# A change to a kernel

A Trainium2 kernel in raw Bass for eight cores. Each change is traced through the code before it is run; then its result is given, and at the end why.

## The inputs

The reference program's inputs, by name, type and shape, before any split over the cores:

~~~text
L0_attn_x: float32 [2, 4096, 4096]
L0_attn_Wq: float32 [4096, 4096]
L0_attn_Wk: float32 [128, 4096]
L0_attn_Wv: float32 [128, 4096]
L0_attn_Wo: float32 [4096, 4096]
L0_ffn_base_W: float32 [4096, 4096]
L0_ffn_router_W: float32 [8, 4096]
L0_ffn_lora_A: float32 [8, 4096, 16]
L0_ffn_lora_B: float32 [8, 16, 4096]
~~~

## The kernel

This version passes the check below. Parts that the changes do not touch are left out, as marked.

~~~python
import contextlib
import math
import numpy as np
import concourse.bass as bass
import concourse.mybir as mybir
from concourse.bass_utils import run_bass_kernel_spmd
F32 = mybir.dt.float32
BF16 = mybir.dt.bfloat16
AF = mybir.ActivationFunctionType
ALU = mybir.AluOpType
AX = mybir.AxisListType
D = 4096
DH = 128
H = 32
TOWN = 1024
TEXT = 1536
NT = 8
NTX = 12
KT = 32
OC = 512
NSLAB = D // OC
EPS = 1e-5
SCALE = 1.0 / float(np.sqrt(DH))
NCORES = 8
ORDER = [2, 3, 4, 5, 6, 7, 8, 9, 0, 1, 10, 11]
NSTEP = 4 * H
FILL_STEPS = 122
NFILL = 56 * KT
LAST = [(6, 0), (6, 1), (6, 2), (7, 0), (7, 1), (7, 2), (6, 3), (7, 3), (6, 4), (7, 4), (6, 5), (7, 5), (6, 6), (7, 6), (6, 7), (7, 7)]
def place(n):
    if n < 112:
        return n // 8, n % 8
    return 8 + LAST[n - 112][0], LAST[n - 112][1]
def _rope_cache(S=4096, Dh=DH, base=10000.0):
    inv_freq = 1.0 / base ** (np.arange(0, Dh, 2, dtype=np.float32) / Dh)
    t = np.arange(S, dtype=np.float32)
    f = np.outer(t, inv_freq)
    cos = np.zeros((S, Dh), dtype=np.float32)
    sin = np.zeros((S, Dh), dtype=np.float32)
    cos[:, 0::2] = np.cos(f); cos[:, 1::2] = np.cos(f)
    sin[:, 0::2] = np.sin(f); sin[:, 1::2] = np.sin(f)
    return cos, sin
def q_unit(U):
    if U < 8:
        return U % 4, U // 4
    return U // 2, U % 2
def q_index(h, half):
    return half * 4 + h if h < 4 else 2 * h + half
def fill_upto(s):
    return min(NFILL, (NFILL * (s + 1) + FILL_STEPS - 1) // FILL_STEPS)
def rope_counts():
    before, after = [], []
# ... lines 53 to 61 left out
def build_program():
    nc = bass.Bass("TRN2", target_bir_lowering=False)
    def din(name, shape, dt=F32):
        return nc.dram_tensor(name, list(shape), dt, kind="ExternalInput").ap()
    x_ext = din("x_ext", (NTX, 4, 128, 1024))
    x_own = din("x_own", (NT, 2, 128, 2048))
    wq_l = din("wq_l", (H, 128, KT, DH))
# ... lines 69 to 74 left out
    sinS = din("sinS", (DH, TOWN))
    ck_l = din("ck_l", (NTX, 128, 2 * DH))
    kb_in = din("kb_in", (128, 2))
    alpha_in = din("alpha_in", (128, 4, 2, 2))
    identity = din("identity", (128, 128))
    out_hbm = nc.dram_tensor("out", [NT, 4, 128, 1024], F32, kind="ExternalOutput").ap()
    z_dram = nc.dram_tensor("z_scratch", [NT, 4, 128, 1024], BF16, kind="Internal").ap()
    xb_dram = nc.dram_tensor("xb_scratch", [NT, 2, 128, 2048], BF16, kind="Internal").ap()
    BASE = 16384 + 64
    RA = BASE
    RB = RA + 65536
    RING = RB + 65536
    MISC = RING + 7 * 8192
    def sb(name, shape, dt, off):
        return nc.alloc_sbuf_tensor_at(name, list(shape), dt, offset=off)
# ... lines 90 to 102 left out
    ve8 = sb("ve8", (128, NT), F32, MISC + 1152)
    M1 = MISC + 1216
    warm = sb("warm", (128, 2), F32, M1 + 22848)
    xst = [sb(f"xst_{i}", (128, D), F32, (RA, RA + 16384, RA + 32768, RB + 32768)[i]) for i in range(4)]
    wkv = sb("wkv", (128, KT, 2 * DH), BF16, RA + 49152)
    attn_T = sb("attn_T", (128, NT, H, 128), BF16, RA)
    ln2T = sb("ln2T", (128, NT, KT, 128), BF16, RA)
    ln1T = [sb(f"ln1T_{i}", (128, KT, 512), BF16, RB + 32768 * i) for i in range(2)]
    proj = sb("proj", (128, NT, D), BF16, RB)
    wq = [sb(f"wq_{i}", (128, KT, DH), BF16, RING + 8192 * i) for i in range(4)]
    R4 = RING + 4 * 8192
    cos_s = sb("cos_s", (128, TOWN), F32, R4)
    sin_s = sb("sin_s", (128, TOWN), F32, R4 + 4096)
    qT = [sb(f"qT_{i}", (128, TOWN), BF16, R4 + 8192 + 2048 * i) for i in range(5)]
    km1 = [sb(f"km1_{i}", (128, DH), BF16, R4 + 16384 + 512 * i) for i in range(2)]
    km2 = [sb(f"km2_{i}", (128, DH), BF16, R4 + 16384 + 256 + 512 * i) for i in range(2)]
    rt1 = [sb(f"rt1_{i}", (128, 512), BF16, R4 + 18432 + 2048 * i) for i in range(2)]
    rt2 = [sb(f"rt2_{i}", (128, 512), BF16, R4 + 18432 + 1024 + 2048 * i) for i in range(2)]
    ck = [sb(f"ck_{i}", (128, 2 * DH), F32, R4 + 22528 + 1024 * i) for i in range(2)]
    piece = [sb(f"piece_{i}", (128, 8, OC), BF16, RING + 8192 * i) for i in range(7)]
    ostage = [sb(f"ostage_{i}", (128, 1024), F32, RA + 4096 * i) for i in range(2 * NT)]
    krT = sb("krT", (128, TEXT), BF16, M1)
    v_sb = sb("v_sb", (128, NTX, DH + 1), BF16, M1 + 3072)
    xt = sb("xt", (128, D), BF16, M1 + 6176)
    hT = sb("hT", (128, KT, 128), BF16, M1 + 14368)
    sig = [sb(f"sig_{i}", (128, 6, 256), BF16, M1 + 6176 + 3072 * i) for i in range(3)]
    blk = [sb(f"blk_{i}", (128, 4, NT, 32), BF16, M1 + 15392 + 2048 * i) for i in range(2)]
    U0 = M1 + 19488
    sm_s = [sb(f"sm_s{i}", (128, 2, 2), F32, U0 + 128 * i) for i in range(2)]
    sm_r = [sb(f"sm_r{i}", (128, 2, 2), F32, U0 + 32 + 128 * i) for i in range(2)]
    sm_u = [sb(f"sm_u{i}", (128, 2, 2), F32, U0 + 64 + 128 * i) for i in range(2)]
    sm_m = [sb(f"sm_m{i}", (128, 2), F32, U0 + 96 + 128 * i) for i in range(2)]
    b1 = [sb(f"b1_{i}", (128, DH), F32, U0 + 256 + 512 * i) for i in range(2)]
    bl = [sb(f"bl_{i}", (128, 2, DH), BF16, U0 + 2304 + 512 * i) for i in range(2)]
    b2 = [sb(f"b2_{i}", (128, DH), F32, U0 + 1280 + 512 * i) for i in range(2)]
    bnp = sb("bnp", (128, NT, 8, 6), F32, M1)
    mx8 = [sb(f"mx8_{i}", (128, 8), F32, M1 + 1536 + 32 * i) for i in range(2)]
    nm1 = [sb(f"nm1_{i}", (128, 1), F32, M1 + 1600 + 32 * i) for i in range(2)]
    e8 = [sb(f"e8_{i}", (128, 8), F32, M1 + 1664 + 32 * i) for i in range(2)]
    g8 = sb("g8", (128, 8), F32, M1 + 1728)
    gs = sb("gs", (128, 1), F32, M1 + 1760)
    rgs = sb("rgs", (128, 1), F32, M1 + 1792)
    w8 = sb("w8", (128, 8), F32, M1 + 1824)
    midg = sb("midg", (128, 128), BF16, M1 + 1856)
    cfin = [sb(f"cfin_{i}", (128, 1), F32, M1 + 2112 + 32 * i) for i in range(2)]
    r2s = sb("r2s", (128, NT), F32, M1 + 2176)
    ar_s = sb("ar_s", (128, KT, 136), BF16, M1 + 2272)
    midgT = sb("midgT", (128, NT, 128), BF16, M1 + 10976)
    bsl = [sb(f"bsl_{i}", (128, OC), BF16, M1 + 13024 + 1024 * i) for i in range(2)]
    xb = [sb(f"xb_{i}", (128, 2048), BF16, M1 + 15072 + 4096 * i) for i in range(2)]
    zst = [sb(f"zst_{i}", (128, 1024), BF16, M1 + 15072 + 2048 * i) for i in range(4)]
    zre = [sb(f"zre_{i}", (128, D), BF16, RA + 8192 * i) for i in range(NT - 3)]
    piece_x = sb("piece_x", (128, 8, OC), BF16, M1 + 2272)
    rope_before, rope_after, rope_done = rope_counts()
    assert rope_done == 4 * 56
    with contextlib.ExitStack() as es:
        ps_all = es.enter_context(nc.psum_tensor("ps_all", [128, 4096], F32))
        ps = [ps_all[:, 512 * i:512 * (i + 1)] for i in range(8)]
        psT = [p.bitcast(BF16) for p in ps]
        GB = [ps[6], ps[7], ps[0], ps[1]]
        def sem(name):
            return nc.alloc_semaphore(name=name)
        s_x = [[sem(f"s_x{i}_{j}") for j in range(4)] for i in range(4)]
        s_const, s_rot, s_id, s_one = sem("s_const"), sem("s_rot"), sem("s_id"), sem("s_one")
        s_ck = [sem("s_ck0"), sem("s_ck1")]
        s_wkv = [sem(f"s_wkv{i}") for i in range(4)]
        s_wq = [sem(f"s_wq{i}") for i in range(4)]
        s_bn, s_mv, s_ve = sem("s_bn"), sem("s_mv"), sem("s_ve")
        s_ln, s_rs, s_nmr = sem("s_ln"), sem("s_rs"), sem("s_nmr")
        s_apa, s_apv = sem("s_apa"), sem("s_apv")
        s_tp, s_tpe = sem("s_tp"), sem("s_tpe")
        s_kv, s_kr, s_vev, s_ktp, s_kte = sem("s_kv"), sem("s_kr"), sem("s_vev"), sem("s_ktp"), sem("s_kte")
        s_q, s_qr, s_qt = sem("s_q"), sem("s_qr"), sem("s_qt")
        s_sc, s_sig, s_av = sem("s_sc"), sem("s_sig"), sem("s_av")
        s_sum, s_rc, s_u, s_um = sem("s_sum"), sem("s_rc"), sem("s_u"), sem("s_um")
        s_b1, s_b2, s_bl = sem("s_b1"), sem("s_b2"), sem("s_bl")
        s_at = [sem("s_at0"), sem("s_at1")]
        s_w = [sem(f"s_w{i}") for i in range(7)]
        s_pc, s_g, s_ev, s_st = sem("s_pc"), sem("s_g"), sem("s_ev"), sem("s_st")
        s_ar = sem("s_ar")
        s_bsl = [sem("s_bsl0"), sem("s_bsl1")]
        s_xbd = sem("s_xbd")
        s_xb = [sem("s_xb0"), sem("s_xb1")]
        s_mv1, s_ve1, s_ln1, s_rs1, s_bi1 = sem("s_mv1"), sem("s_ve1"), sem("s_ln1"), sem("s_rs1"), sem("s_bi1")
        s_nmx, s_mx = sem("s_nmx"), sem("s_mx")
        s_tn, s_z, s_zb, s_mv2, s_v2, s_ln2, s_rs2 = sem("s_tn"), sem("s_z"), sem("s_zb"), sem("s_mv2"), sem("s_v2"), sem("s_ln2"), sem("s_rs2")
        s_sp0 = [sem(f"s_sp0_{i}") for i in range(NT)]
        s_sp1 = sem("s_sp1")
        s_lp, s_lpe = sem("s_lp"), sem("s_lpe")
        s_r, s_ga, s_ex, s_gv, s_mg, s_mt, s_mte = sem("s_r"), sem("s_ga"), sem("s_ex"), sem("s_gv"), sem("s_mg"), sem("s_mt"), sem("s_mte")
        s_fmv, s_fve, s_fln, s_frs, s_fc = sem("s_fmv"), sem("s_fve"), sem("s_fln"), sem("s_frs"), sem("s_fc")
        s_fo, s_add = sem("s_fo"), sem("s_add")
        s_zl = [sem(f"s_zl{i}") for i in range(4)]
        s_os = [[sem(f"s_os{t}_{k}") for k in range(2)] for t in range(NT)]
        s_wx, s_warm = sem("s_wx"), sem("s_warm")
        s_tr, s_mxp = sem("s_tr"), sem("s_mxp")
        s_zr = [sem(f"s_zr{i}") for i in range(NT - 3)]
        def ln1T_tile(k0, k1, i):
            if i < 8:
                return ln1T[i // 4][:, k0:k1, (i % 4) * 128:(i % 4 + 1) * 128]
            return hT[:, k0:k1, :]
        def x_slot(i):
            return i if i < 4 else (i - 4) % 3
        def x_use(i):
            return 1 if i < 4 else (i - 4) // 3 + 2
        def stage(t, k):
            if k < 2:
                return ostage[2 * t + k]
            return ostage[2 * max(t - 1, 0) + k - 2]
        def slot_uses(g):
            return 16 * (g // 7 + 1)
        with nc.Block() as block:
            @block.sync
            def _(sync):
                def load_x(i):
                    for q in range(4):
                        sync.dma_start(out=xst[x_slot(i)][:, 1024 * q:1024 * q + 1024], in_=x_ext[ORDER[i], q]).then_inc(s_x[x_slot(i)][q], 16)
                load_x(0)
                load_x(1)
                sync.dma_start(out=ck[0][:, :], in_=ck_l[0]).then_inc(s_ck[0], 16)
                sync.dma_start(out=ck[1][:, :], in_=ck_l[1]).then_inc(s_ck[1], 16)
                load_x(2)
                load_x(3)
                sync.dma_start(out=kb[:, :], in_=kb_in[:, :]).then_inc(s_const, 16)
                sync.dma_start(out=alpha[:, :, :, :], in_=alpha_in[:, :, :, :]).then_inc(s_const, 16)
                for i in range(4, NTX):
                    before = i - 4 if i < 7 else i - 3
                    sync.wait_ge(s_apa, 2 * before + 2)
                    sync.wait_ge(s_apv, 2 * before + 2)
                    load_x(i)
                    if i == 4:
                        sync.dma_start(out=cos_s[:, :], in_=cosT[:, :]).then_inc(s_rot, 16)
                        sync.dma_start(out=sin_s[:, :], in_=sinS[:, :]).then_inc(s_rot, 16)
                sync.wait_ge(s_mx, NT)
                for a in range(4):
                    for i in range(4):
                        sync.dma_start(out=mx8t[32 * a:32 * a + 32, 2 * i:2 * i + 2], in_=mx8n[32 * i:32 * i + 32, 2 * a:2 * a + 2]).then_inc(s_mxp, 16)
                for h in range(H):
                    sync.wait_ge(s_tr, 4 * (h + 1))
                    for i in range(4 if h < H - 1 else 2):
                        for j in range(4):
                            sync.dma_start(out=attn_T[32 * j:32 * j + 32, 2 * i:2 * i + 2, h, :], in_=blk[h & 1][32 * i:32 * i + 32, j, :, :].rearrange("p (u t) c -> p u (t c)", u=2)).then_inc(s_at[h & 1], 16)
                def load_xb(t, hf):
                    if t >= 1:
                        sync.wait_ge(s_z, 2 * (t - 1) + hf + 1)
                    sync.dma_start(out=xb[hf][:, :], in_=xb_dram[t, hf]).then_inc(s_xb[hf], 16)
                def spill(t, hf):
                    sync.wait_ge(s_z, 2 * t + hf + 1)
                    sync.dma_start(out=z_dram[t, 2 * hf:2 * hf + 2].rearrange("q p c -> p q c"), in_=proj[:, t, 2048 * hf:2048 * hf + 2048].rearrange("p (q c) -> p q c", q=2)).then_inc(s_sp1 if hf else s_sp0[t], 16)
                sync.wait_ge(s_xbd, 32 * NT)
                sync.wait_ge(s_g, 48)
                load_xb(0, 0)
                load_xb(0, 1)
                for t in range(NT):
                    for hf in range(2):
                        if t + 1 < NT:
                            load_xb(t + 1, hf)
                        spill(t, hf)
                for t in range(NT):
                    for k in range(4):
                        sync.wait_ge(s_add, 4 * t + k + 1)
                        sync.dma_start(out=out_hbm[t, k], in_=stage(t, k)[:, :]).then_inc(s_os[t][k // 2], 16)
                for t in range(NT):
                    for k in range(2):
                        sync.wait_ge(s_os[t][k], 32)
            @block.gpsimd
            def _(gpsimd):
                gpsimd.dma_start(out=identB[:, :], in_=identity[:, :]).then_inc(s_id, 16)
                gpsimd.memset(v_sb[:, :, DH:DH + 1], 1.0).then_inc(s_one, 1)
                gpsimd.wait_ge(s_x[2][1], 16)
                for p in range(4):
                    gpsimd.dma_start(out=wkv[:, 8 * p:8 * p + 8, :], in_=wkv_l[p]).then_inc(s_wkv[p], 16)
                for h in range(H):
                    if h < 4:
                        i = 3 + h
                        gpsimd.wait_ge(s_x[x_slot(i)][3], 16 * x_use(i))
                    else:
                        gpsimd.wait_ge(s_q, q_index(h - 4, 1) + 1)
                    gpsimd.dma_start(out=wq[h & 3][:, :, :], in_=wq_l[h]).then_inc(s_wq[h & 3], 16)
                    if 8 <= h < 24:
                        t, hf = (h - 8) // 2, h % 2
                        gpsimd.dma_start(out=xb_dram[t, hf], in_=x_own[t, hf]).then_inc(s_xbd, 16)
                def load_piece(g):
                    if g < 4:
                        gpsimd.wait_ge(s_q, q_index(28 + g, 1) + 1)
                    elif g < 7:
                        gpsimd.wait_ge(s_qt, 64)
                        if g > 4:
                            gpsimd.wait_ge(s_sc, 3 * NSTEP)
                    else:
                        s, pc = (g - 7) // 4, (g - 7) % 4
                        if pc < 3:
                            gpsimd.wait_ge(s_pc, 3 * s + pc + 1)
                        else:
                            gpsimd.wait_ge(s_g, 8 * (s + 1))
                    src = wo_l[g // 4, g % 4] if g < 32 else base_l[(g - 32) // 4, g % 4]
                    gpsimd.dma_start(out=piece[g % 7][:, :, :], in_=src).then_inc(s_w[g % 7], 16)
                for g in range(63):
                    if 36 <= g < 39:
                        gpsimd.wait_ge(s_g, 65 + 2 * (g - 36))
                    load_piece(g)
                    if g == 48:
                        gpsimd.wait_ge(s_r, NT)
                        gpsimd.dma_start(out=piece_x[:, :, :], in_=base_l[7, 3]).then_inc(s_wx, 16)
                    if g == 7:
                        gpsimd.wait_ge(s_av, 2 * NSTEP)
                        gpsimd.dma_start(out=ar_s[:, :, :], in_=ar_l[:, :, :]).then_inc(s_ar, 16)
                    if g >= 32 and g % 4 == 2:
                        s = (g - 32) // 4
                        if s >= 2:
                            gpsimd.wait_ge(s_g, 64 + 8 * (s - 1))
                        gpsimd.dma_start(out=bsl[s & 1][:, :], in_=b_l[s]).then_inc(s_bsl[s & 1], 16)
                for t in range(NT):
                    gpsimd.wait_ge(s_sp0[t], 16)
                gpsimd.wait_ge(s_sp1, 16 * NT)
                for t in range(3):
                    for k in range(4):
                        if t >= 1:
                            gpsimd.wait_ge(s_add, 4 * (t - 1) + k + 1)
                        gpsimd.dma_start(out=zst[k][:, :], in_=z_dram[t, k]).then_inc(s_zl[k], 16)
                for t in range(3, NT):
                    for k in range(2):
                        gpsimd.wait_ge(s_os[t - 2][k], 32)
                    gpsimd.dma_start(out=zre[t - 3][:, :].rearrange("p (q c) -> p q c", q=4), in_=z_dram[t].rearrange("q p c -> p q c")).then_inc(s_zr[t - 3], 16)
            @block.tensor
            def _(tensor):
                def transposes(i, g):
                    G = 4 * i + g
                    tensor.wait_ge(s_apv if g % 2 else s_apa, 2 * i + g // 2 + 1)
                    if G >= 2:
                        tensor.wait_ge(s_tpe, G - 1)
                    for k in range(8):
                        mm = tensor.transpose(psT[G & 1][:, k * 128:(k + 1) * 128], xt[:, (8 * g + k) * 128:(8 * g + k + 1) * 128], identB[:, :])
                    mm.then_inc(s_tp, 1)
                def q_matmul(U, k):
                    h, half = q_unit(U)
                    if k == 0:
                        tensor.wait_ge(s_wq[h & 3], 16 * (h // 4 + 1))
                        if U >= 2:
                            tensor.wait_ge(s_qr, U - 1)
                    mm = tensor.matmul(ps[6 + (U & 1)][:, :], wq[h & 3][:, k, :], ln1T[half][:, k, :], start=(k == 0), stop=(k == KT - 1))
                    if k == KT - 1:
                        mm.then_inc(s_q, 1)
                def kv_matmul(i, k):
                    if k == 0:
                        tensor.wait_ge(s_tpe, 4 * i + 4)
                        if i >= 2:
                            tensor.wait_ge(s_vev, i - 1)
                    if i == 0 and k % 8 == 0:
                        tensor.wait_ge(s_wkv[k // 8], 16)
                    mm = tensor.matmul(ps[2 + (i & 1)][:, 0:256], ln1T_tile(k, k + 1, i)[:, 0, :], wkv[:, k, :], start=(k == 0), stop=(k == KT - 1))
                    if k == KT - 1:
                        mm.then_inc(s_kv, 1)
                def kv(i):
                    for k in range(KT):
                        kv_matmul(i, k)
                def tile_with_query(i, U):
                    for k in range(KT):
                        if k in (0, 16):
                            transposes(i, k // 8)
                            transposes(i, k // 8 + 1)
                        q_matmul(U, k)
                def tile_with_kv(i):
                    for k in range(KT):
                        if k in (0, 16):
                            transposes(i, k // 8)
                            transposes(i, k // 8 + 1)
                        kv_matmul(i - 1, k)
                def k_transpose(i):
                    tensor.wait_ge(s_kr, 2 * i + 2)
                    if i >= 1:
                        tensor.wait_ge(s_kte, i)
                    tensor.matmul(ps[5][:, 0:128], km1[i & 1][:, :], identB[:, :], start=True, stop=False)
                    tensor.matmul(ps[5][:, 0:128], km2[i & 1][:, :], identB[:, :], start=False, stop=True).then_inc(s_ktp, 1)
                def score_unit(s, u):
                    h, c = s // 4, s % 4
                    if u == 0:
                        tensor.wait_ge(s_qt, q_index(h, c // 2) + 1)
                        if s < 4:
                            tensor.wait_ge(s_kte, 12 if c == 3 else 10)
                    if s >= 1:
                        tensor.wait_ge(s_sig, 3 * (s - 1) + u + 1)
                    for jj in range(2):
                        j = 2 * u + jj
                        mm = tensor.matmul(ps[u][:, jj * 256:(jj + 1) * 256], krT[:, 256 * c + 128 * j:256 * c + 128 * j + 128], qT[h % 5][:, 256 * c:256 * c + 256], start=True, stop=True)
                    mm.then_inc(s_sc, 1)
                def weighted(s):
                    h, c = s // 4, s % 4
                    if s == 0:
                        tensor.wait_ge(s_one, 1)
                        tensor.wait_ge(s_kte, NTX)
                        tensor.wait_ge(s_vev, NTX)
                    tensor.wait_ge(s_sig, 3 * s + 3)
                    for qh in range(2):
                        if s >= 1:
                            tensor.wait_ge(s_bl, 2 * (s - 1) + qh + 1)
                        for part in range(3):
                            for jj in range(2):
                                j = 2 * part + jj
                                mm = tensor.matmul(ps[4 + qh][:, 130 * part:130 * part + 129], sig[s % 3][:, j, qh * 128:(qh + 1) * 128], v_sb[:, 2 * c + j, :], start=(jj == 0), stop=(jj == 1))
                        mm.then_inc(s_av, 1)
                def group_matmul(n, k):
                    s, t = place(n)
                    g = 4 * s + k // 8
                    weights = piece_x if g == 63 else piece[g % 7]
                    if t == 0 and k % 8 == 0:
                        if g == 63:
                            tensor.wait_ge(s_wx, 16)
                        else:
                            tensor.wait_ge(s_w[g % 7], slot_uses(g))
                    if k == 0 and n >= 4:
                        tensor.wait_ge(s_ev, n - 3)
                    src = attn_T if n < 64 else ln2T
                    mm = tensor.matmul(GB[n % 4][:, :], src[:, t, k, :], weights[:, k % 8, :], start=(k == 0), stop=(n < 64 and k == KT - 1))
                    if t == 7 and k in (7, 15, 23):
                        mm.then_inc(s_pc, 1)
                    if n < 64 and k == KT - 1:
                        mm.then_inc(s_g, 1)
                def rider(n):
                    s, t = place(n)
                    s -= 8
                    if t == 0:
                        tensor.wait_ge(s_bsl[s & 1], 16 * (s // 2 + 1))
                    tensor.matmul(GB[n % 4][:, :], midgT[:, t, :], bsl[s & 1][:, :], start=False, stop=True).then_inc(s_g, 1)
# ... lines 427 to 450 left out
                k_transpose(6)
                for i in range(8, NTX):
                    tile_with_query(i, i - 4)
                    kv(i)
                    k_transpose(i - 1)
                tensor.wait_ge(s_vev, NTX - 1)
                for u in range(3):
                    score_unit(0, u)
                k_transpose(NTX - 1)
                early = 0
                for s in range(NSTEP):
                    m = fill_upto(s - 1) if s >= 1 else 0
                    end = fill_upto(s)
                    for u in range(3):
                        if 0 < s < NSTEP - 1:
                            score_unit(s + 1, u)
                        stop = min(end, m + 5) if u < 2 else end
                        while m < stop:
                            q_matmul(8 + m // KT, m % KT)
                            m += 1
                        if s == 0:
                            score_unit(1, u)
                    if s >= FILL_STEPS:
                        for _ in range(10):
                            if early % 30 == 0:
                                tensor.wait_ge(s_qr, 63 + early // 30)
                            if early == 0:
                                tensor.wait_ge(s_at[0], 256 * 14)
                                tensor.wait_ge(s_at[1], 256 * 14)
                            if early == 28:
                                tensor.wait_ge(s_at[0], 256 * 15)
                                tensor.wait_ge(s_at[1], 256 * 15)
                            group_matmul(early // 30, early % 30)
                            early += 1
                    weighted(s)
                tensor.wait_ge(s_sig, 3 * NSTEP)
                for n in (2, 3):
                    for k in range(30):
                        group_matmul(n, k)
                tensor.wait_ge(s_at[0], 256 * 16)
                for n in range(4):
                    group_matmul(n, 30)
                tensor.wait_ge(s_at[1], 256 * 16)
                for n in range(4):
                    group_matmul(n, 31)
                def ln2_transposes(t, g):
                    G = 4 * t + g
                    tensor.wait_ge(s_z, 2 * t + g // 2 + 1)
                    if G >= 2:
                        tensor.wait_ge(s_lpe, G - 1)
                    for k in range(8):
                        mm = tensor.transpose(psT[2 + (G & 1)][:, k * 128:(k + 1) * 128], proj[:, t, (8 * g + k) * 128:(8 * g + k + 1) * 128], identB[:, :])
                    mm.then_inc(s_lp, 1)
                def last_three(n):
                    for k0 in range(0, KT, 8):
                        for m in range(n, n + 3):
                            for k in range(k0, k0 + 8):
                                group_matmul(m, k)
                                if m >= 64 and k == KT - 1:
                                    rider(m)
                for k in range(KT):
                    group_matmul(4, k)
                last_three(5)
                for n in range(8, 56, 8):
                    for m in range(n, n + 5):
                        for k in range(KT):
                            group_matmul(m, k)
                    last_three(n + 5)
                for n in range(56, 64):
                    for k in range(KT):
                        if n >= 60 and k in (0, 16):
                            ln2_transposes(n - 60, k // 8)
                            ln2_transposes(n - 60, k // 8 + 1)
                        group_matmul(n, k)
                def router(t):
                    if t == 0:
                        tensor.wait_ge(s_ar, 16)
                    if t >= 2:
                        tensor.wait_ge(s_mte, t - 1)
                    tensor.wait_ge(s_lpe, 4 * t + 4)
                    for k in range(KT):
                        mm = tensor.matmul(ps[4 + (t & 1)][:, 0:136], ln2T[:, t, k, :], ar_s[:, k, :], start=(k == 0), stop=(k == KT - 1))
                    mm.then_inc(s_r, 1)
                def mid_transpose(t):
                    tensor.wait_ge(s_mg, t + 1)
                    tensor.matmul(ps[4 + (t & 1)][:, 256:384], midg[:, :], identB[:, :], start=True, stop=True).then_inc(s_mt, 1)
                def base_first(t):
                    for k in range(KT):
                        if t < 4 and k in (0, 16):
                            ln2_transposes(t + 4, k // 8)
                            ln2_transposes(t + 4, k // 8 + 1)
                        group_matmul(64 + t, k)
                        if k == 23:
                            mid_transpose(t)
                    tensor.wait_ge(s_mte, t + 1)
                    rider(64 + t)
# ... lines 547 to 553 left out
                for n in range(72, 112, 8):
                    for m in range(n, n + 5):
                        for k in range(KT):
                            group_matmul(m, k)
                        rider(m)
                    last_three(n + 5)
                for n in range(112, 128):
                    for k in range(KT):
                        group_matmul(n, k)
                    rider(n)
            @block.vector
            def _(vector):
                def stats_half(i, hf):
                    p = i & 1
                    if i >= 2 and hf == 0:
                        vector.wait_ge(s_nmr, i - 1)
                    for j in range(4 * hf, 4 * hf + 4):
                        if j % 2 == 0:
                            vector.wait_ge(s_x[x_slot(i)][j // 2], 16 * x_use(i))
                        op = vector.bn_stats(bnA[p][:, j, :], xst[x_slot(i)][:, j * 512:(j + 1) * 512])
                    if hf == 1:
                        op.then_inc(s_bn, 1)
                def stats_end(i):
                    p = i & 1
                    vector.wait_ge(s_bn, i + 1)
                    vector.bn_aggr(mv[p][:, :], bnA[p][:, :, :]).then_inc(s_mv, 1)
                    vector.wait_ge(s_mv, i + 1)
                    vector.tensor_scalar(ve[p][:, :], mv[p][:, 1:2], EPS, None, ALU.add)
                    vector.tensor_scalar(nm[p][:, :], mv[p][:, 0:1], -1.0, None, ALU.mult).then_inc(s_ve, 1)
                    if i < NT:
                        vector.tensor_scalar(mx8n[:, 2 * (i % 4) + i // 4:2 * (i % 4) + i // 4 + 1], mv[p][:, 0:1], 1.0, None, ALU.mult).then_inc(s_mx, 1)
                def k_rope(i):
                    p = i & 1
                    kbank = ps[2 + (i & 1)]
                    vector.wait_ge(s_kv, i + 1)
                    vector.wait_ge(s_ck[p], 16 * (i // 2 + 1))
                    if i >= 2:
                        vector.wait_ge(s_ktp, i - 1)
                    vector.tensor_mul(km1[p][:, :], kbank[:, 0:128], ck[p][:, 0:128]).then_inc(s_kr, 1)
                    vector.tensor_mul(km2[p][:, 0:64], kbank[:, 64:128], ck[p][:, 128:192])
                    vector.tensor_mul(km2[p][:, 64:128], kbank[:, 0:64], ck[p][:, 192:256]).then_inc(s_kr, 1)
                def rope_op(U, o):
                    h, half = q_unit(U)
                    p = U & 1
                    bank = ps[6 + p]
                    cols = slice(512 * half, 512 * half + 512)
                    if o == 0:
                        vector.wait_ge(s_q, U + 1)
                        if U == 0:
                            vector.wait_ge(s_rot, 32)
                        if U >= 2:
                            vector.wait_ge(s_qt, U - 1)
                        vector.tensor_mul(rt1[p][:, :], bank[:, :], cos_s[:, cols])
                    elif o == 1:
                        vector.tensor_mul(rt2[p][0:64, :], bank[64:128, :], sin_s[64:128, cols])
                    elif o == 2:
                        vector.tensor_mul(rt2[p][64:128, :], bank[0:64, :], sin_s[0:64, cols]).then_inc(s_qr, 1)
                    else:
                        vector.wait_ge(s_qr, U + 1)
                        if h >= 5:
                            vector.wait_ge(s_sc, 12 * (h - 4))
                        vector.tensor_add(qT[h % 5][:, cols], rt1[p][:, :], rt2[p][:, :]).then_inc(s_qt, 1)
                def stats(i):
                    stats_half(i, 0)
                    stats_half(i, 1)
                    stats_end(i)
                def normalize(i):
                    p = i & 1
                    vector.wait_ge(s_nmr, i + 1)
                    for q in (1, 3):
                        if i >= 1:
                            vector.wait_ge(s_tp, 4 * (i - 1) + q + 1)
                        vector.tensor_scalar(xt[:, 1024 * q:1024 * q + 1024], xst[x_slot(i)][:, 1024 * q:1024 * q + 1024], rs[p][:, :], nmr[p][:, :], ALU.mult, ALU.add).then_inc(s_apv, 1)
                def rope(U):
                    for o in range(4):
                        rope_op(U, o)
                vector.memset(warm[:, :], 1.0).then_inc(s_warm, 1)
                for i in range(3):
                    stats(i)
                    normalize(i)
                stats_half(3, 0)
                k_rope(0)
                stats_half(3, 1)
                stats_end(3)
                normalize(3)
                k_rope(1)
                stats(4)
                k_rope(2)
                normalize(4)
                k_rope(3)
                rope(0)
                stats(5)
                normalize(5)
                rope(1)
                for i in range(5, 7):
                    k_rope(i - 1)
                    stats(i + 1)
                    normalize(i + 1)
                    rope(i - 3)
                stats(8)
                normalize(8)
                k_rope(6)
                for i in range(8, NTX):
                    k_rope(i - 1)
                    if i + 1 < NTX:
                        stats(i + 1)
                        normalize(i + 1)
                    rope(i - 4)
                k_rope(NTX - 1)
                vector.wait_ge(s_const, 32)
                for s in range(NSTEP):
                    h, c = s // 4, s % 4
                    p = s & 1
                    for qh in range(2):
                        vector.wait_ge(s_av, 2 * s + qh + 1)
                        vector.tensor_scalar(sm_s[p][:, qh, :], ps[4 + qh][:, 128:389:260], ps[4 + qh][:, 258:259], None, ALU.add).then_inc(s_sum, 1)
                    vector.wait_ge(s_sum, 2 * s + 2)
                    vector.reciprocal(sm_r[p][:, :, :], sm_s[p][:, :, :]).then_inc(s_rc, 1)
                    vector.wait_ge(s_rc, s + 1)
                    vector.tensor_mul(sm_u[p][:, :, :], sm_r[p][:, :, :], alpha[:, c, :, :]).then_inc(s_u, 1)
                    vector.wait_ge(s_u, s + 1)
                    vector.tensor_add(sm_m[p][:, :], sm_u[p][:, :, 0], sm_u[p][:, :, 1]).then_inc(s_um, 1)
                    for m in range(*rope_before[s]):
                        rope_op(8 + m // 4, m % 4)
                    vector.wait_ge(s_um, s + 1)
                    for qh in range(2):
                        vector.wait_ge(s_b1, 2 * s + qh + 1)
                        vector.scalar_tensor_tensor(b2[qh][:, :], ps[4 + qh][:, 130:258], sm_m[p][:, qh:qh + 1], b1[qh][:, :], ALU.mult, ALU.add).then_inc(s_b2, 1)
                    if s >= 2:
                        vector.wait_ge(s_tr, s - 1)
                    for qh in range(2):
                        vector.wait_ge(s_b2, 2 * s + qh + 1)
                        vector.scalar_tensor_tensor(bl[p][:, qh, :], ps[4 + qh][:, 260:388], sm_u[p][:, qh, 1:2], b2[qh][:, :], ALU.mult, ALU.add).then_inc(s_bl, 1)
                    for m in range(*rope_after[s]):
                        rope_op(8 + m // 4, m % 4)
                    if c == 0 and h >= 2:
                        vector.wait_ge(s_at[h & 1], 256 * (h // 2))
                    vector.wait_ge(s_bl, 2 * s + 2)
                    vector.transpose(blk[h & 1][:, :, 2 * c:2 * c + 2, :].rearrange("p j t c -> p t j c"), bl[p][:, :, :].rearrange("p t (j r) -> p t j r", j=4)).then_inc(s_tr, 1)
                def group_stats(n):
                    s, t = place(n)
                    s %= 8
                    vector.wait_ge(s_ev, n + 1)
                    vector.bn_stats(bnp[:, t, s, :], proj[:, t, s * OC:(s + 1) * OC]).then_inc(s_st, 1)
                vector.wait_ge(s_mxp, 256)
                vector.tensor_scalar(nmx8[:, :], mx8t[:, :], -1.0, None, ALU.mult).then_inc(s_nmx, 1)
                for n in range(56):
                    group_stats(n)
                def small_1(t):
                    group_stats(56 + t)
                    vector.wait_ge(s_st, 57 + t)
                    vector.bn_aggr(mv[0][:, :], bnp[:, t, :, :]).then_inc(s_mv1, 1)
                    vector.wait_ge(s_mv1, t + 1)
                    if t >= 1:
                        vector.wait_ge(s_bi1, t)
                    vector.tensor_scalar(ve[0][:, :], mv[0][:, 1:2], EPS, None, ALU.add)
                    vector.tensor_scalar(nm[0][:, :], mv[0][:, 0:1], -1.0, None, ALU.mult).then_inc(s_ve1, 1)
                def residual(t, hf):
                    cols = slice(2048 * hf, 2048 * hf + 2048)
                    vector.wait_ge(s_xb[hf], 16 * (t + 1))
                    vector.wait_ge(s_tn, 2 * t + hf + 1)
                    vector.tensor_add(proj[:, t, cols], proj[:, t, cols], xb[hf][:, :]).then_inc(s_z, 1)
# ... lines 716 to 726 left out
                def gate_a(t):
                    lg = ps[4 + (t & 1)][:, 128:136]
                    p = t & 1
                    vector.wait_ge(s_r, t + 1)
                    vector.max(mx8[p][:, :], lg).then_inc(s_ga, 1)
                    vector.wait_ge(s_ga, 2 * t + 1)
                    vector.wait_ge(s_rs2, t + 1)
                    vector.tensor_scalar(nm1[p][:, :], mx8[p][:, 0:1], r2s[:, t:t + 1], -1.0, ALU.mult, ALU.mult).then_inc(s_ga, 1)
# ... lines 735 to 749 left out
                for t in range(NT):
# ... lines 751 to 753 left out
                    if t >= 1:
                        early = t - 1 if t < 4 else 2 * t - 5
                        z_stats(early // 2, early % 2)
                    if t == 7:
                        gate_b(0)
# ... lines 759 to 779 left out
                def fin_stats(t, n):
                    p = t & 1
                    vector.wait_ge(s_st, n + 1)
                    vector.bn_aggr(mv[p][:, :], bnp[:, t, :, :]).then_inc(s_fmv, 1)
                    vector.wait_ge(s_fmv, t + 1)
                    if t >= 2:
                        vector.wait_ge(s_fc, t - 1)
                    vector.tensor_add(ve[p][:, :], mv[p][:, 1:2], eps8[:, t:t + 1])
                    vector.tensor_scalar(nm[p][:, :], mv[p][:, 0:1], -1.0, None, ALU.mult).then_inc(s_fve, 1)
                for n in range(112, 128):
                    s, t = place(n)
                    group_stats(n)
                    if s == 15:
                        fin_stats(t, n)
                        for k in range(4):
                            if t < 3:
                                vector.wait_ge(s_zl[k], 16 * (t + 1))
                            else:
                                vector.wait_ge(s_zr[t - 3], 16)
                            vector.wait_ge(s_fo, 4 * t + k + 1)
                            addend = zst[k][:, :] if t < 3 else zre[t - 3][:, 1024 * k:1024 * k + 1024]
                            vector.tensor_add(stage(t, k)[:, :], stage(t, k)[:, :], addend).then_inc(s_add, 1)
            @block.scalar
            def _(scalar):
                scalar.wait_ge(s_warm, 1)
                scalar.activation(out=warm[:, 1:2], in_=warm[:, 0:1], func=AF.Ln)
                def evict_v(i):
                    scalar.wait_ge(s_kr, 2 * i + 2)
                    scalar.activation(out=v_sb[:, ORDER[i], 0:DH], in_=ps[2 + (i & 1)][:, 128:256], func=AF.Copy).then_inc(s_vev, 1)
                    if i + 2 < NTX:
                        scalar.dma_start(out=ck[i & 1][:, :], in_=ck_l[i + 2]).then_inc(s_ck[i & 1], 16)
                def evict_k(i):
                    e = ORDER[i]
                    scalar.wait_ge(s_ktp, i + 1)
                    scalar.activation(out=krT[:, e * 128:(e + 1) * 128], in_=ps[5][:, 0:128], func=AF.Copy).then_inc(s_kte, 1)
                def rstd(k, p):
                    scalar.wait_ge(s_ve, k + 1)
                    scalar.activation(out=ve[p][:, :], in_=ve[p][:, :], func=AF.Ln).then_inc(s_ln, 1)
                    scalar.wait_ge(s_ln, k + 1)
                    if k >= 2:
                        scalar.wait_ge(s_apv, 2 * (k - 1))
                    scalar.activation(out=rs[p][:, :], in_=ve[p][:, :], func=AF.Exp, scale=-0.5).then_inc(s_rs, 1)
                    scalar.wait_ge(s_rs, k + 1)
                    scalar.activation(out=nmr[p][:, :], in_=nm[p][:, :], func=AF.Copy, scale=rs[p][:, :]).then_inc(s_nmr, 1)
                    scalar.wait_ge(s_nmr, k + 1)
                def normalize(i, q):
                    p = i & 1
                    if q == 0:
                        rstd(i, p)
                    if i >= 1:
                        scalar.wait_ge(s_tp, 4 * (i - 1) + q + 1)
                    scalar.activation(out=xt[:, 1024 * q:1024 * q + 1024], in_=xst[x_slot(i)][:, 1024 * q:1024 * q + 1024], func=AF.Identity, scale=rs[p][:, :], bias=nmr[p][:, :]).then_inc(s_apa, 1)
                def evict_ln1(i, g):
                    G = 4 * i + g
                    scalar.wait_ge(s_tp, G + 1)
                    if i >= 9 and g == 0:
                        scalar.wait_ge(s_kv, i)
                    scalar.activation(out=ln1T_tile(8 * g, 8 * g + 8, i), in_=psT[G & 1][:, :], func=AF.Copy).then_inc(s_tpe, 1)
                for i in range(3):
                    normalize(i, 0)
                    normalize(i, 2)
                    for g in range(4):
                        evict_ln1(i, g)
                evict_v(0)
                normalize(3, 0)
                normalize(3, 2)
                for g in range(4):
                    evict_ln1(3, g)
                evict_k(0)
                evict_v(1)
                normalize(4, 0)
                normalize(4, 2)
                evict_k(1)
                evict_v(2)
                for g in range(4):
                    evict_ln1(4, g)
                evict_k(2)
                evict_v(3)
                normalize(5, 0)
                normalize(5, 2)
                for i in range(5, NTX):
                    evict_ln1(i, 0)
                    evict_ln1(i, 1)
                    if i + 1 < NTX:
                        normalize(i + 1, 0)
                    evict_ln1(i, 2)
                    evict_ln1(i, 3)
                    if i + 1 < NTX:
                        normalize(i + 1, 2)
                    evict_v(i - 1)
                    evict_k(i - 2)
                evict_k(NTX - 2)
                evict_v(NTX - 1)
                def sigmoid(s, u):
                    scalar.wait_ge(s_sc, 3 * s + u + 1)
                    if s >= 3 and u == 0:
                        scalar.wait_ge(s_av, 2 * (s - 2))
                    b = 1 if s % 4 == 3 and u == 2 else 0
                    scalar.activation(out=sig[s % 3][:, 2 * u:2 * u + 2, :], in_=ps[u][:, :], func=AF.Sigmoid, scale=SCALE, bias=kb[:, b:b + 1]).then_inc(s_sig, 1)
                def first_part(s):
                    for qh in range(2):
                        if qh == 0:
                            scalar.wait_ge(s_u, s + 1)
                        if s >= 1:
                            scalar.wait_ge(s_b2, 2 * (s - 1) + qh + 1)
                        scalar.activation(out=b1[qh][:, :], in_=ps[4 + qh][:, 0:128], func=AF.Copy, scale=sm_u[s & 1][:, qh, 0:1]).then_inc(s_b1, 1)
                scalar.wait_ge(s_const, 32)
                for u in range(3):
                    sigmoid(0, u)
                evict_k(NTX - 1)
                for s in range(NSTEP):
                    if s + 1 < NSTEP:
# ... lines 892 to 897 left out
                first_part(NSTEP - 1)
                scalar.wait_ge(s_tr, NSTEP)
                for i in range(2, 4):
                    for j in range(4):
                        scalar.dma_start(out=attn_T[32 * j:32 * j + 32, 2 * i:2 * i + 2, H - 1, :], in_=blk[1][32 * i:32 * i + 32, j, :, :].rearrange("p (u t) c -> p u (t c)", u=2)).then_inc(s_at[1], 16)
                def evict(n):
                    s, t = place(n)
                    s %= 8
                    scalar.wait_ge(s_g, n + 1)
                    scalar.activation(out=proj[:, t, s * OC:(s + 1) * OC], in_=GB[n % 4][:, :], func=AF.Copy).then_inc(s_ev, 1)
                def evict_base(t):
                    scalar.wait_ge(s_sp0[t], 16)
                    evict(64 + t)
# ... lines 911 to 923 left out
                def ln2_evict(t, g):
                    G = 4 * t + g
                    scalar.wait_ge(s_lp, G + 1)
                    scalar.activation(out=ln2T[:, t, 8 * g:8 * g + 8, :], in_=psT[2 + (G & 1)][:, :], func=AF.Copy).then_inc(s_lpe, 1)
                def gate_scale(t):
                    scalar.wait_ge(s_v2, t + 1)
                    if t >= 1:
                        scalar.wait_ge(s_rs2, t)
                    scalar.activation(out=ve[1][:, :], in_=ve8[:, t:t + 1], func=AF.Ln).then_inc(s_ln2, 1)
                    scalar.wait_ge(s_ln2, t + 1)
                    scalar.activation(out=r2s[:, t:t + 1], in_=ve[1][:, :], func=AF.Exp, scale=-0.5).then_inc(s_rs2, 1)
                def gate_exp(t):
                    p = t & 1
                    scalar.wait_ge(s_ga, 2 * t + 2)
                    scalar.activation(out=e8[p][:, :], in_=ps[4 + p][:, 128:136], func=AF.Exp, scale=r2s[:, t:t + 1], bias=nm1[p][:, :]).then_inc(s_ex, 1)
                def evict_mid(t):
                    scalar.wait_ge(s_mt, t + 1)
                    scalar.activation(out=midgT[:, t, :], in_=ps[4 + (t & 1)][:, 256:384], func=AF.Copy).then_inc(s_mte, 1)
# ... lines 942 to 998 left out
                def finish(t):
# ... lines 1000 to 1009 left out
                    for k in range(4):
                        if k >= 2 and t < 2:
                            scalar.wait_ge(s_os[0][0 if t == 0 else k // 2], 32)
                        elif k >= 2:
                            scalar.wait_ge(s_os[t - 1][0], 32)
# ... lines 1015 to 1027 left out
    def slabs(w):
        return np.ascontiguousarray(w.T.reshape(4, 8, 128, NSLAB, OC).transpose(3, 0, 2, 1, 4))
# ... lines 1030 to 1073 left out
def kernel(**inputs):
    in_maps = _host_inputs(inputs)
    nc = build_program()
    res = run_bass_kernel_spmd(nc, in_maps, core_ids=list(range(NCORES)))
    out = np.empty((2, 4096, D), dtype=np.float32)
    for core in range(NCORES):
        b, q = core // 4, core % 4
        rows = res.results[core]["out"].transpose(0, 2, 1, 3).reshape(4, 2, 4, 32, D)
        out[b, 1024 * q:1024 * (q + 1)] = rows.transpose(1, 2, 0, 3, 4).reshape(TOWN, D)
    return out
~~~

## The check

Each version is built for the chip and then run in the instruction-level simulator with its race detector on. The run must end, and the outputs must be finite and agree with the reference within bounds. A version can fail by a data race, a semaphore race, a deadlock, NaN or inf, wrong values, a read of memory that it has not written, or a refusal by the build. The simulator fills memory that was never written with NaN and refuses most reads of bytes that still belong to an earlier tile. The race detector takes semaphore waits and drains, with what follows from them, as order. Queue order serves between TensorE's matmuls and transposes, except in the row-tile case below; on another engine it does not order a compute instruction's write after an earlier compute instruction's read, whatever the distance. It also counts as data races, when nothing orders them, two engines on one PSUM bank and 32-partition quadrant, reads included; two matmuls from different row tiles of one tiling mode into one bank and quadrant; and two Pool instructions in which different Q7 cores both read or both write the same 16 partitions, the cores being counted from each operand's start partition. A wait on an engine's compute instruction covers its earlier compute instructions. Most reads of SBUF or PSUM bytes last written under another tensor's name are refused, padding included.

## Change 1, to the kernel above

~~~diff
--- before.py
+++ after.py
@@ -126,7 +126,7 @@
     xt = sb("xt", (128, D), BF16, M1 + 6176)
     hT = sb("hT", (128, KT, 128), BF16, M1 + 14368)
     sig = [sb(f"sig_{i}", (128, 6, 256), BF16, M1 + 6176 + 3072 * i) for i in range(3)]
-    blk = [sb(f"blk_{i}", (128, 4, NT, 32), BF16, M1 + 15392 + 2048 * i) for i in range(2)]
+    blk = [sb(f"blk_{i}", (128, 4, NT, 32), BF16, (M1 + 15392, M1 + 17440, R4 + 22528)[i]) for i in range(3)]
     U0 = M1 + 19488
     sm_s = [sb(f"sm_s{i}", (128, 2, 2), F32, U0 + 128 * i) for i in range(2)]
     sm_r = [sb(f"sm_r{i}", (128, 2, 2), F32, U0 + 32 + 128 * i) for i in range(2)]
@@ -176,7 +176,7 @@
         s_sc, s_sig, s_av = sem("s_sc"), sem("s_sig"), sem("s_av")
         s_sum, s_rc, s_u, s_um = sem("s_sum"), sem("s_rc"), sem("s_u"), sem("s_um")
         s_b1, s_b2, s_bl = sem("s_b1"), sem("s_b2"), sem("s_bl")
-        s_at = [sem("s_at0"), sem("s_at1")]
+        s_at = [sem(f"s_at{i}") for i in range(3)]
         s_w = [sem(f"s_w{i}") for i in range(7)]
         s_pc, s_g, s_ev, s_st = sem("s_pc"), sem("s_g"), sem("s_ev"), sem("s_st")
         s_ar = sem("s_ar")
@@ -241,7 +241,7 @@
                     sync.wait_ge(s_tr, 4 * (h + 1))
                     for i in range(4 if h < H - 1 else 2):
                         for j in range(4):
-                            sync.dma_start(out=attn_T[32 * j:32 * j + 32, 2 * i:2 * i + 2, h, :], in_=blk[h & 1][32 * i:32 * i + 32, j, :, :].rearrange("p (u t) c -> p u (t c)", u=2)).then_inc(s_at[h & 1], 16)
+                            sync.dma_start(out=attn_T[32 * j:32 * j + 32, 2 * i:2 * i + 2, h, :], in_=blk[h % 3][32 * i:32 * i + 32, j, :, :].rearrange("p (u t) c -> p u (t c)", u=2)).then_inc(s_at[h % 3], 16)
                 def load_xb(t, hf):
                     if t >= 1:
                         sync.wait_ge(s_z, 2 * (t - 1) + hf + 1)
@@ -275,7 +275,7 @@
                 for h in range(H):
                     if h < 4:
                         i = 3 + h
-                        gpsimd.wait_ge(s_x[x_slot(i)][3], 16 * x_use(i))
+                        gpsimd.wait_ge(s_x[x_slot(i)][(3, 1, 0, 0)[h]], 16 * x_use(i))
                     else:
                         gpsimd.wait_ge(s_q, q_index(h - 4, 1) + 1)
                     gpsimd.dma_start(out=wq[h & 3][:, :, :], in_=wq_l[h]).then_inc(s_wq[h & 3], 16)
@@ -289,6 +289,8 @@
                         gpsimd.wait_ge(s_qt, 64)
                         if g > 4:
                             gpsimd.wait_ge(s_sc, 3 * NSTEP)
+                        if g == 6:
+                            gpsimd.wait_ge(s_at[2], 256 * 10)
                     else:
                         s, pc = (g - 7) // 4, (g - 7) % 4
                         if pc < 3:
@@ -472,25 +474,29 @@
                             score_unit(1, u)
                     if s >= FILL_STEPS:
                         for _ in range(10):
-                            if early % 30 == 0:
-                                tensor.wait_ge(s_qr, 63 + early // 30)
+                            if early % 28 == 0 and early < 56:
+                                tensor.wait_ge(s_qr, 63 + early // 28)
                             if early == 0:
-                                tensor.wait_ge(s_at[0], 256 * 14)
-                                tensor.wait_ge(s_at[1], 256 * 14)
-                            if early == 28:
-                                tensor.wait_ge(s_at[0], 256 * 15)
-                                tensor.wait_ge(s_at[1], 256 * 15)
-                            group_matmul(early // 30, early % 30)
+                                tensor.wait_ge(s_at[0], 256 * 10)
+                                tensor.wait_ge(s_at[1], 256 * 9)
+                                tensor.wait_ge(s_at[2], 256 * 9)
+                            if early == 56:
+                                tensor.wait_ge(s_at[1], 256 * 10)
+                                tensor.wait_ge(s_at[2], 256 * 10)
+                            if early < 56:
+                                group_matmul(early // 28, early % 28)
+                            else:
+                                group_matmul((early - 56) // 2, 28 + early % 2)
                             early += 1
                     weighted(s)
                 tensor.wait_ge(s_sig, 3 * NSTEP)
                 for n in (2, 3):
                     for k in range(30):
                         group_matmul(n, k)
-                tensor.wait_ge(s_at[0], 256 * 16)
+                tensor.wait_ge(s_at[0], 256 * 11)
                 for n in range(4):
                     group_matmul(n, 30)
-                tensor.wait_ge(s_at[1], 256 * 16)
+                tensor.wait_ge(s_at[1], 256 * 11)
                 for n in range(4):
                     group_matmul(n, 31)
                 def ln2_transposes(t, g):
@@ -686,10 +692,10 @@
                         vector.scalar_tensor_tensor(bl[p][:, qh, :], ps[4 + qh][:, 260:388], sm_u[p][:, qh, 1:2], b2[qh][:, :], ALU.mult, ALU.add).then_inc(s_bl, 1)
                     for m in range(*rope_after[s]):
                         rope_op(8 + m // 4, m % 4)
-                    if c == 0 and h >= 2:
-                        vector.wait_ge(s_at[h & 1], 256 * (h // 2))
+                    if c == 0 and h >= 3:
+                        vector.wait_ge(s_at[h % 3], 256 * (h // 3))
                     vector.wait_ge(s_bl, 2 * s + 2)
-                    vector.transpose(blk[h & 1][:, :, 2 * c:2 * c + 2, :].rearrange("p j t c -> p t j c"), bl[p][:, :, :].rearrange("p t (j r) -> p t j r", j=4)).then_inc(s_tr, 1)
+                    vector.transpose(blk[h % 3][:, :, 2 * c:2 * c + 2, :].rearrange("p j t c -> p t j c"), bl[p][:, :, :].rearrange("p t (j r) -> p t j r", j=4)).then_inc(s_tr, 1)
                 def group_stats(n):
                     s, t = place(n)
                     s %= 8
@@ -855,17 +861,11 @@
                     evict_ln1(4, g)
                 evict_k(2)
                 evict_v(3)
-                normalize(5, 0)
-                normalize(5, 2)
                 for i in range(5, NTX):
-                    evict_ln1(i, 0)
-                    evict_ln1(i, 1)
-                    if i + 1 < NTX:
-                        normalize(i + 1, 0)
-                    evict_ln1(i, 2)
-                    evict_ln1(i, 3)
-                    if i + 1 < NTX:
-                        normalize(i + 1, 2)
+                    normalize(i, 0)
+                    normalize(i, 2)
+                    for g in range(4):
+                        evict_ln1(i, g)
                     evict_v(i - 1)
                     evict_k(i - 2)
                 evict_k(NTX - 2)
~~~

### Trace

1. Hunks in order.
 - `blk` becomes three buffers, the third at `R4 + 22528`.
 - `s_at` becomes three semaphores.
 - The sync copies into `attn_T` use `blk[h % 3]` and `s_at[h % 3]`.
 - The `wq` loads for h < 4 wait on quarter `(3, 1, 0, 0)[h]` of an x load.
 - `load_piece(6)` gains a wait for `s_at[2]` at 2560.
 - The 60 early matmuls on the tensor queue are split 28 + 28 + 4, with new `s_at` and `s_qr` thresholds; the final waits change to 11 heads.
 - The vector transpose writes `blk[h % 3]` and waits 256 * (h // 3) from h = 3.
 - The scalar loop for tiles 5 to 11 is regrouped into whole `normalize` calls, four evictions, `evict_v`, `evict_k`.

2. Address of `blk[2]`. One blk holds 4 * 8 * 32 * 2 = 2048 bytes per partition. `R4 + 22528` is RING + 55296, so it ends at RING + 57344, which is exactly MISC. It covers `ck_0` and `ck_1` (1024 bytes each) and the tail of `piece_6` (RING + 49152 to RING + 57344). `rt2_1` ends at R4 + 22528, so it is not touched.

3. Does the first write to `blk[2]` (head 2, s = 8) follow the last read of `ck`? The reader is `k_rope(11)` on the vector queue, and issue order there does not suffice. `k_rope(11)` raises `s_kr` to 24, `evict_v(11)` waits for it and raises `s_vev` to 12, `weighted(0)` has `tensor.wait_ge(s_vev, NTX)`, and the vector waits on `s_av`. That chain orders the write after the reads. All 2048 bytes are then written under the blk name by c = 0..3 before the sync copy waits `s_tr` at 12.

4. Does `piece_6` overwrite `blk[2]` too early? Heads 2, 5, ..., 29 use slot 2: ten heads, 16 copies of 16 each, so 2560. The added `gpsimd.wait_ge(s_at[2], 256 * 10)` is met only when head 29's last copy has landed. The Trainium skill's DMA page says the full increment is what shows landed data, and this total is full.

5. Slot reuse. Head 3 waits `s_at[0]` at 256, head 15 at 1280, head 30 at 2560. Heads before h in the same slot number h // 3, so each wait is the full count, and later copies cannot stand in for earlier ones because they need the later transposes. Head 31 gives 31 % 3 = 1, so the unchanged scalar copies with `blk[1]` and `s_at[1]` still name the right slot.

6. Early matmuls. At s = 122, early = 0, k runs 0..27. Slot 0 has heads 0..27 (10), slot 1 heads 1..25 (9), slot 2 heads 2..26 (9), matching 10, 9, 9. At early = 28, n = 1 begins and `s_qr` is awaited at 64, so the bank of the last query unit is free. At early = 56 (s = 127) k is 28 and 29; heads 28 and 29 make slots 1 and 2 ten each. Indices 56..59 give (0,28), (0,29), (1,28), (1,29). Each bank keeps one start at k = 0. The final waits of 11 cover heads 30 and 31. This hunk closes.

7. `wq` waits. h = 1 waits quarter 1 of tile 4 at 32, h = 2 and 3 quarter 0 of tiles 5 and 6 at 32. The `wq` slots share no bytes with `xst`, and nothing earlier lives in RING + 0 to RING + 32768. The wait only paces the loads, and each threshold is reachable by the sync queue's loads.

8. Scalar regrouping. In the old loop, trip i issued `normalize(i + 1, 0)` before `evict_v(i - 1)`. In the new loop `normalize(i + 1, 0)` comes in the next trip, after `evict_v(i - 1)` and `evict_k(i - 2)`. Does the vector queue issue `k_rope(i - 1)` before it needs `s_nmr` of tile i + 1?

9. First trip, i = 5. `evict_v(4)` waits `s_kr` at 10, from `k_rope(4)`. The vector loop at its i = 5 runs `k_rope(4)`, then `stats(6)`, `normalize(6)`. `k_rope(4)` precedes the wait on tile 6's `s_nmr`, so this order agrees. Trip i = 6: `evict_v(5)` needs `k_rope(5)`, which precedes the vector's `normalize(7)`. This also agrees in the two printed queues; the tensor lines for these tiles (427 to 450) are left out.

10. Trip i = 7. The scalar queue issues `normalize(7, 0)`, `normalize(7, 2)`, the four evictions of tile 7, then `evict_v(6)` with `scalar.wait_ge(s_kr, 2 * i + 2)`, that is 14. By then `rstd` has run for k = 0..7, so `s_nmr` is 8.

11. On the vector side the loop `for i in range(5, 7)` ends with `k_rope(5)`, `stats(7)`, `normalize(7)`, `rope(3)`. `s_kr` is 12. Next come `stats(8)`, `normalize(8)`, `k_rope(6)`, in that order. `normalize(8)` opens with `vector.wait_ge(s_nmr, i + 1)`, that is 9.

12. The ninth `s_nmr` increment is in `rstd(8, 0)`, called from the scalar `normalize(8, 0)`, which now stands in trip i = 8, behind `evict_v(6)`. `evict_v(6)` needs `s_kr` 14, raised only by `k_rope(6)`, which stands behind the vector's `normalize(8)`. Scalar waits for vector and vector for scalar. `s_kr` is raised only in `k_rope` and `s_nmr` only in `rstd` in the printed lines. The old order placed `normalize(8, 0)` inside trip 7 between evictions, ahead of `evict_v(6)`, so the cycle is new.

13. Can either side get past? The Trainium skill's PSUM page calls the ScalarE and VectorE queues strict FIFO, and both waits sit in those in-order streams. A stalled wait cannot be skipped.

14. Remaining tiles: trips 8 to 11 have `k_rope(i - 1)` ahead of `normalize(i + 1)` on the vector queue and would agree, but they are not reached.

15. Weighing. The three-slot blk rotation and early matmuls close on their waits. The cycle of steps 10 to 12 holds on every schedule and comes in the projection phase, before any attention step. The forecast is a hang, with `s_kr` at 12 against 14 and `s_nmr` at 8 against 9.

Verdict before the run: it deadlocks (chance of passing: 2 in 100).

### Result

The version deadlocked.

~~~text
DeadlockException: Deadlock detected!
simulate(): machine quiescent with 5 timeline(s) still parked — deadlock:
  Core 0: DVE waits for ACT, ACT waits for DVE.
  Core 0: DVE is stuck at I-12790 (EventSemaphore, just before kernel.py:632): s_nmr (Sem135) is 8 and must be >= 9. ACT I-17159 (Activation, kernel.py:829) would add 1, but comes 11 instructions after I-17148, where ACT is stuck; 3 more instructions would add to it.
  Core 0: ACT is stuck at I-17148 (EventSemaphore, just before kernel.py:814): s_kr (Sem141) is 12 and must be >= 14. DVE I-12798 (TensorTensor, kernel.py:598) would add 1, but comes 8 instructions after I-12790, where DVE is stuck; 11 more instructions would add to it.
  Core 0: SP is stuck at I-240 (EventSemaphore, just before kernel.py:219): s_apa (Sem136) is 16 and must be >= 18. ACT I-17162 (Activation, kernel.py:837) would add 1, but comes 14 instructions after I-17148, where ACT is stuck; 7 more instructions would add to it.
  Core 0: PE is stuck at I-1978 (EventSemaphore, just before kernel.py:377): s_kr (Sem141) is 12 and must be >= 14. DVE I-12798 (TensorTensor, kernel.py:598) would add 1, but comes 8 instructions after I-12790, where DVE is stuck; 11 more instructions would add to it.
  Core 0: PL is stuck at I-960 (EventSemaphore, just before kernel.py:281): s_q (Sem145) is 4 and must be >= 5. PE I-2055 (Matmult, kernel.py:345) would add 1, but comes 77 instructions after I-1978, where PE is stuck; 59 more instructions would add to it.
~~~

## Trying a fix

Step 12 found this cycle: DVE's `s_nmr` 8 against 9 is `normalize(8)`, and ACT's `s_kr` 12 against 14 is `evict_v(6)`. The repair issues `k_rope(6)` before `normalize(8)` on the vector queue, leaving the scalar regrouping whole. SP, PE and PL only follow.

~~~diff
--- before.py
+++ after.py
@@ -658,6 +658,6 @@
                     rope(i - 3)
                 stats(8)
+                k_rope(6)
                 normalize(8)
-                k_rope(6)
                 for i in range(8, NTX):
                     k_rope(i - 1)
~~~

PE already stood at `k_transpose(6)`, so `s_kv` 7 and `s_ktp` 5 likely hold without tile 8, and `evict_v(4)` has loaded `ck[0]`. `k_rope(6)` can then release `evict_v(6)`, and `normalize(8, 0)` follows. Trips 8 to 11 agree on both queues. The remaining risk is a fault in the three-slot `blk` rotation, never reached before; its counts recount cleanly. Chance of passing: 90 in 100.

The patched version passed the check.

The run confirms that the cycle is gone and that the printed and left-out lines hold together; the patched version was not run on a chip. The patch cures the fault. On the vector queue `normalize(8)` now stands behind the wait of `k_rope(6)` for `s_kv`. Issuing `normalize(8, 0)` before `evict_v(6)` on the scalar queue would also break this cycle, as the old order did; that version was not run. The forecast's "likely" for `s_kv` and `s_ktp` guessed at left-out tensor lines.

## Why change 1 failed

The rule is that of step 13, from the Trainium skill's PSUM page: ScalarE and VectorE queues are strict FIFO, so two queues that each hold the other's awaited increment behind their own wait never move. Before the change, trip 7 of the scalar loop issued `normalize(i + 1, 0)` ahead of `evict_v(i - 1)`, which protected the vector order. A chip would therefore hang too (not run).

The trace in hindsight. The forecast of a hang was right, and steps 10 to 12 decided it. One slip, in step 14: "trips 8 to 11 have `k_rope(i - 1)` ahead of `normalize(i + 1)`". On the vector queue `if i + 1 < NTX` skips the call at i = 11, so this holds for trips 8 to 10; of the two calls, trip 11 has only `k_rope(10)`. Step 1 is also loose in calling the `s_qr` thresholds new: their values stay 63 and 64, and only the second wait moves, from `early` = 30 to 28. The passing run supports the closings of steps 2 to 7 on the blk slots, the early matmuls and the `wq` waits, as the patched version leaves those lines alone. Step 9 noted that tensor lines are left out; the verdict did not rest on them.

To carry over. When calls are regrouped on one in-order engine queue, list for each moved call the semaphore it raises and the wait it now stands behind, then check every hand-ordered trip of the partner engine, including calls placed between loops such as `normalize(8)` and `k_rope(6)`.
